# State-space layers, expert mixture, gated linear attention and windowed attention blocks

A Trainium2 kernel in raw Bass, and a series of changes to it. Each change is traced through the code, then its result is given.

One float32 SBUF arena is cut into views by `carve` and `keep`, and eight PSUM banks take the tensor engine's matmul and transpose outputs. Each of the five engines runs its own program, and named semaphores, many with counts computed from the layer number, order them. In the state-space part the scalar engine forms exponentials and sines, the vector and Pool engines build the powers and kernels of the next layer, the sync and scalar queues move operands into `tp` and `zu`, and the tensor engine multiplies. `Chain` counts waits between dependent instructions of one engine, also inside `Fori` loops. The expert mixture, linear attention and windowed attention with feed-forward follow on the same arena and banks.

## The inputs

The reference program's inputs, by name, type and shape:

~~~text
L0_attn_x: float32 [1, 2048, 128]
L0_attn_ln_w: float32 [4, 128]
L0_attn_ln_b: float32 [4, 128]
L0_attn_log_dt: float32 [4, 128]
L0_attn_A_re_log: float32 [4, 128, 32]
L0_attn_A_im: float32 [4, 128, 32]
L0_attn_C_re: float32 [4, 128, 32]
L0_attn_C_im: float32 [4, 128, 32]
L0_attn_D_skip: float32 [4, 128]
L0_attn_W_out: float32 [4, 256, 128]
L0_attn_b_out: float32 [4, 256]
L0_ffn_P_w: float32 [64, 128]
L0_ffn_U1: float32 [12, 64]
L0_ffn_U2: float32 [12, 64]
L0_ffn_U3: float32 [12, 64]
L0_ffn_W1: float32 [12, 512, 128]
L0_ffn_W2: float32 [12, 128, 512]
L0_ffn_b2: float32 [12, 128]
L0_c: float32 [1, 128]
L0_wmod: float32 [128, 768]
L1_attn_Wq: float32 [128, 128]
L1_attn_Wf: float32 [128, 128]
L1_attn_Wi: float32 [128, 128]
L1_attn_Wo: float32 [128, 128]
L1_ffn_wqkv: float32 [2, 128, 1536]
L1_ffn_q_scale: float32 [2, 64]
L1_ffn_k_scale: float32 [2, 64]
L1_ffn_wo: float32 [2, 512, 128]
L1_ffn_ln_g: float32 [2, 128]
L1_ffn_ln_b: float32 [2, 128]
L1_ffn_w1: float32 [2, 128, 682]
L1_ffn_b1: float32 [2, 682]
L1_ffn_w2: float32 [2, 341, 128]
L1_ffn_b2: float32 [2, 128]
L1_c: float32 [1, 128]
L1_wmod: float32 [128, 768]
~~~

## The kernel

This version passes the check below. Parts that the changes do not touch are left out, as marked.

~~~python
import math
from contextlib import ExitStack
import numpy as np
import concourse.bass as bass
from concourse import mybir
STAGE = "full"
F32 = mybir.dt.float32
ALU = mybir.AluOpType
ACT = mybir.ActivationFunctionType
AX = mybir.AxisListType
P = 128
N_TOK = 2048
TILES = N_TOK // P
BLOCKS = N_TOK // 512
EPS_LN = 1e-5
S4_LAYERS = 4
MODES = 32
GROUPS = P // MODES
HG = P // GROUPS
CHUNK = 64
CHUNKS = N_TOK // CHUNK
LOW = 16
HIGH = CHUNK // LOW
NEAR = LOW + HIGH
ONE = LOW - 2
N_EXP = NEAR + CHUNKS
MAGIC = 1.5 * 2.0 ** 23
# ... lines 28 to 30 left out
PIECES = 4
PIECE = HG // PIECES
EXPERTS, TOP, HIDDEN, ADDR = 12, 3, 512, 64
ROUTERS = 3
HID_CHUNKS = HIDDEN // P
LIN_HEADS, LIN_DIM = 16, 8
DEPTH, HEADS, HEAD_DIM, WINDOW = 2, 8, 64, 64
FF = int(P * 4 * 2 / 3)
FF_CHUNKS = [(0, P), (P, P), (2 * P, FF - 2 * P)]
KEYS = WINDOW + P
QK_SCALE = 8.0
MASKED = -1e30
# ... lines 43 to 54 left out
def window_mask():
    i = np.arange(P)[:, None] + WINDOW
    j = np.arange(KEYS)[None, :]
    return np.where((i < j) | (i > j + WINDOW), MASKED, 0.0).astype(np.float32)
def exponents():
    e = [LOW - 1 - b for b in range(LOW)] + [LOW * (HIGH - 1 - a) for a in range(HIGH)] + [CHUNK * c for c in range(CHUNKS)]
    return np.array(e, np.float32)
class Chain:
    def __init__(self, engine, semaphore):
        self.engine, self.semaphore = engine, semaphore
        self.n = self.base = self.seen = 0
    def mark(self, instruction):
        instruction.then_inc(self.semaphore, 1)
        self.seen += 1
        self.n = self.base + self.seen
    def wait(self):
        self.engine.wait_ge(self.semaphore, self.n)
    def link(self, instruction):
        self.mark(instruction)
        self.wait()
    def body(self, step, per_step):
        self.start, self.per_step = self.n, per_step
        self.base, self.seen = step * per_step + self.start, 0
        self.n = self.base
    def leave(self, steps):
        assert self.seen == self.per_step, (self.seen, self.per_step)
        self.n = self.base = self.start + steps * self.per_step
        self.seen = 0
def program(nc, dram, out, stage):
    ctx = ExitStack()
    with ctx:
        sems = {}
        def sem(name):
            if name not in sems:
                sems[name] = ctx.enter_context(nc.semaphore(name))
            return sems[name]
        ARENA = 53000
        arena = ctx.enter_context(nc.sbuf_tensor("arena", [P, ARENA], F32))
        bank = [ctx.enter_context(nc.psum_tensor(f"bank{i}", [P, 512], F32)) for i in range(8)]
        def carve(at, *dims, parts=P):
            n = int(np.prod(dims))
            assert at + n <= ARENA, (at, dims)
            v = arena[0:parts, at:at + n]
            if len(dims) == 2:
                v = v.rearrange("p (a b) -> p a b", a=dims[0])
            if len(dims) == 3:
                v = v.rearrange("p (a b c) -> p a b c", a=dims[0], b=dims[1])
            return v
        top = [0]
        def keep(*dims, parts=P):
            at = top[0]
            top[0] += int(np.prod(dims))
            return carve(at, *dims, parts=parts)
# ... lines 108 to 243 left out
        share_d = nc.dram_tensor("share_d", [ROUTERS * EXPERTS, N_TOK], F32, kind="Internal").ap()
        k_pad = nc.dram_tensor("k_pad", [P, 2 * CHUNK], F32, kind="Internal").ap()
        block = ctx.enter_context(nc.Block())
        LN_A, LN_B, LN_C, LN_D = 0, 1 + S4_LAYERS, 2 + S4_LAYERS, 3 + S4_LAYERS
        LN_S4, LN_FF = 1, 4 + S4_LAYERS
        def going_back(n):
            return n if isinstance(n, int) and n == LN_A else n - S4_LAYERS
        def ln_pe_tokens(pe, src, written=None, base=0):
            for b in range(BLOCKS):
                if written is not None:
                    pe.wait_ge(sem(written), base + b + 1)
                for t in range(4):
                    c = 4 * b + t
                    last = nc.tensor.transpose(bank[b][:, t * P:(t + 1) * P], src[:, c * P:(c + 1) * P], ident)
                last.then_inc(sem("ln_tokens"), 1)
        def ln_pe_back(pe, n, normed):
            for b in range(BLOCKS):
                pe.wait_ge(sem("ln_normed"), going_back(n) * BLOCKS + b + 1)
                for t in range(4):
                    c = 4 * b + t
                    last = nc.tensor.transpose(bank[4 + b][:, t * P:(t + 1) * P], normed[:, c, :], ident)
                last.then_inc(sem("ln_back"), 1)
        def ln_dve_stats(dve, n):
            for b in range(BLOCKS):
                dve.wait_ge(sem("ln_tokens"), n * BLOCKS + b + 1)
                for t in range(4):
                    c = 4 * b + t
                    nc.vector.bn_stats(stats[:, c, :], bank[b][:, t * P:(t + 1) * P]).then_inc(sem("ln_stats"), 1)
            dve.wait_ge(sem("ln_stats"), n * TILES + TILES)
            nc.vector.memset(turn_mark[:, 0:1], 0.0)
            for c in range(TILES):
                nc.vector.bn_aggr(mean_var[:, c, :], stats[:, c, :]).then_inc(sem("ln_aggr"), 1)
        def ln_dve(dve, n, normed):
            ln_dve_stats(dve, n)
            dve.wait_ge(sem("ln_rstd"), n + 1)
            for b in range(BLOCKS):
                for t in range(4):
                    c = 4 * b + t
                    last = nc.vector.tensor_scalar(normed[:, c, :], bank[b][:, t * P:(t + 1) * P],
                                                   mean_var[:, c, 0:1], rstd[:, c:c + 1],
                                                   ALU.subtract, ALU.mult)
                    if t == 3:
                        last.then_inc(sem("ln_normed"), 1)
        def ln_pool(pool, n):
            pool.wait_ge(sem("ln_aggr"), n * TILES + TILES)
            nc.gpsimd.tensor_tensor(var_eps, mean_var[:, :, 1], eps_col, ALU.add).then_inc(sem("ln_eps"), 1)
            pool.wait_ge(sem("ln_eps"), n + 1)
            nc.gpsimd.tensor_tensor(rstd, var_eps, neg_half, ALU.pow).then_inc(sem("ln_rstd"), 1)
        def ln_act(act, n, out_name, dst, scale, bias):
            for b in range(BLOCKS):
                act.wait_ge(sem("ln_back"), going_back(n) * BLOCKS + b + 1)
                nc.scalar.activation(dst[:, 512 * b:512 * b + 512], bank[4 + b][:, :], ACT.Identity,
                                     bias=bias, scale=scale).then_inc(sem(out_name), 1)
        def s4_dve_angles(dve, G):
            V = nc.vector
            dve.wait_ge(sem("s4_exps"), G + 1)
            V.scalar_tensor_tensor(dta[:, 0, :], exps[:, 1, :], -1.0, exps[:, 0, :], ALU.mult, ALU.mult)
            V.tensor_tensor(dta[:, 1, :], prm[:, 2, :], exps[:, 0, :], ALU.mult).then_inc(sem("s4_dta"), 1)
            dve.wait_ge(sem("s4_dta"), G + 1)
            V.tensor_tensor(mag, dta[:, 0, :].unsqueeze(2).to_broadcast([P, HG, NEAR]),
                            expo[:, 0:NEAR].unsqueeze(1).to_broadcast([P, HG, NEAR]), ALU.mult).then_inc(sem("s4_marg"), 1)
        def s4_dve_reduce(dve, chain, G):
            V = nc.vector
            link = chain.link
            dve.wait_ge(sem("s4_turns"), G + 1)
            for part in (TWO_PI_1, TWO_PI_2, TWO_PI_3):
                link(V.scalar_tensor_tensor(theta, turns, -part, theta, ALU.mult, ALU.add))
            V.tensor_scalar(theta, theta, 3.1415925, -3.1415925, ALU.min, ALU.max).then_inc(sem("s4_theta"), 1)
        def s4_dve_powers(dve, chain, G):
            V = nc.vector
            link = chain.link
            a_im, c_re, c_im = (prm[:, i, :] for i in (2, 3, 4))
            e_are = exps[:, 1, :]
            dve.wait_ge(sem("s4_sin"), G * 3 + 3)
            dve.wait_ge(sem("s4_mag"), G * 2 + 2)
            s0, s1, s2, s3, s4_, s5, s6, s7, cd_re, c2_im, c2_re, cd_im = small
            V.tensor_copy(s0, theta[:, :, ONE])
            V.tensor_tensor(anc_re, mag, cosn[:, :, 0:NEAR], ALU.mult)
            V.tensor_tensor(anc_im, mag, sn[:, :, 0:NEAR], ALU.mult).then_inc(sem("s4_anchors"), 1)
            dve.wait_ge(sem("s4_anchors"), G + 1)
            link(V.scalar_tensor_tensor(s1, mag[:, :, ONE], 1.0, tanh, ALU.add, ALU.mult))
            link(V.tensor_tensor(s1, s1, cosn[:, :, ONE], ALU.mult))
            link(V.scalar_tensor_tensor(s1, s0, -2.0, s1, ALU.mult, ALU.add))
            e_re, e_im = s1, anc_im[:, :, ONE]
            V.tensor_tensor(s2, e_are, e_are, ALU.mult)
            link(V.tensor_tensor(s3, a_im, a_im, ALU.mult))
            link(V.tensor_tensor(s2, s2, s3, ALU.add))
            link(V.reciprocal(s2, s2))
            V.tensor_tensor(s3, e_im, a_im, ALU.mult)
            V.tensor_tensor(s4_, e_re, e_are, ALU.mult)
            V.tensor_tensor(s5, e_im, e_are, ALU.mult)
            link(V.tensor_tensor(s6, e_re, a_im, ALU.mult))
            V.tensor_tensor(s3, s3, s4_, ALU.subtract)
            link(V.scalar_tensor_tensor(s5, s5, -1.0, s6, ALU.mult, ALU.subtract))
            V.scalar_tensor_tensor(s3, s3, 2.0, s2, ALU.mult, ALU.mult)
            link(V.scalar_tensor_tensor(s5, s5, 2.0, s2, ALU.mult, ALU.mult))
            V.tensor_tensor(s4_, c_re, s3, ALU.mult)
            V.tensor_tensor(s6, c_im, s5, ALU.mult)
            V.tensor_tensor(s7, c_re, s5, ALU.mult)
            link(V.tensor_tensor(s0, c_im, s3, ALU.mult))
            V.tensor_tensor(cd_re, s4_, s6, ALU.subtract).then_inc(sem("s4_cd"), 1)
            link(V.tensor_tensor(cd_im, s7, s0, ALU.add))
            dve.wait_ge(sem("s4_cd"), G + 1)
            w_re, w_im = anc_re[:, :, ONE], anc_im[:, :, ONE]
            V.tensor_tensor(s3, cd_re, w_re, ALU.mult)
            V.tensor_tensor(s4_, cd_im, w_im, ALU.mult)
            V.tensor_tensor(s5, cd_re, w_im, ALU.mult)
            link(V.tensor_tensor(s6, cd_im, w_re, ALU.mult))
            V.tensor_tensor(c2_re, s3, s4_, ALU.subtract)
            V.tensor_tensor(c2_im, s5, s6, ALU.add).then_inc(sem("s4_coef"), 1)
            dve.wait_ge(sem("s4_coef"), G + 1)
            V.tensor_tensor(four(pow_re), hi(anc_re), lo(anc_re), ALU.mult)
            link(V.tensor_tensor(four(k_re), hi(anc_im), lo(anc_im), ALU.mult))
            V.tensor_tensor(pow_re, pow_re, k_re, ALU.subtract).then_inc(sem("s4_pow_re"), 1)
            dve.wait_ge(sem("s4_pow_re"), G + 1)
            V.tensor_tensor(k_re, pow_re, c2_re.unsqueeze(2).to_broadcast([P, HG, CHUNK]), ALU.mult).then_inc(sem("s4_k_re"), 1)
        def s4_dve_layer(dve, chain, L, more):
            V = nc.vector
# ... lines 362 to 382 left out
            for k in range(PIECES):
                dve.wait_ge(sem("s4_in_ps"), L * PIECES + k + 1)
                last = V.transpose(glu_sig[:, 512 * k:512 * k + 512], bank[k][:, :])
            link(last)
            dve.wait_ge(sem("s4_phases"), L + 1)
            phi_c, phi_s = cosn[:, :, NEAR:N_EXP], sn[:, :, NEAR:N_EXP]
            in_re, in_im = states[:, :, 0, :], states[:, :, 1, :]
# ... lines 390 to 400 left out
            V.tensor_tensor(b_re[:, :, 0:c1], sa_, gr, ALU.mult)
            V.tensor_tensor(b_im[:, :, 0:c1], sb_, gi, ALU.mult)
            V.tensor_tensor(sa_, sa_, gi, ALU.mult)
            link(V.tensor_tensor(sb_, sb_, gr, ALU.mult))
            V.memset(u_re[:, :, 0], 0.0)
            V.memset(u_im[:, :, 0], 0.0)
            V.tensor_tensor(u_re[:, :, 1:CHUNKS], b_re[:, :, 0:c1], b_im[:, :, 0:c1], ALU.subtract)
            V.scalar_tensor_tensor(u_im[:, :, 1:CHUNKS], sa_, -1.0, sb_, ALU.mult, ALU.subtract).then_inc(sem("s4_u"), 1)
            if more:
                dve.wait_ge(sem("s4_pow_moved"), L * 128 + 128)
                s4_dve_powers(dve, chain, L + 1)
            dve.wait_ge(sem("s4_y"), L * PIECES + PIECES)
            V.transpose(yT, glu_sig).then_inc(sem("s4_yT"), 1)
            for b in range(BLOCKS):
                dve.wait_ge(sem("s4_sig"), L * BLOCKS + b + 1)
                sl = slice(512 * b, 512 * b + 512)
                link(V.scalar_tensor_tensor(glu_sig[:, sl], bank[4 + 2 * (b % 2)][:, :], b_out[:, 0:1],
                                            glu_sig[:, sl], ALU.add, ALU.mult))
                V.tensor_tensor(hT[:, sl], hT[:, sl], glu_sig[:, sl], ALU.add).then_inc(sem("s4_h"), 1)
        def s4_pe_layer(pe, L, first):
            T = nc.tensor
# ... lines 422 to 434 left out
            for k in range(PIECES):
                pe.wait_ge(sem("s4_back"), L * (HG // 2) + HG // 2 - 3 + k)
                T.matmul(bank[4 + k][0:GROUPS, :], sel[:, 0, :], k_re[:, PIECE * k:PIECE * (k + 1), :], start=True, stop=False)
                T.matmul(bank[4 + k][0:GROUPS, :], sel[:, 1, :], k_im[:, PIECE * k:PIECE * (k + 1), :], start=False, stop=True).then_inc(sem("s4_k_ps"), 1)
            pe.wait_ge(sem("s4_k_rows"), L * (PIECES + 1) + 1)
            pe.wait_ge(sem("s4_layer_in"), L * 64 + 64)
            T.matmul(bank[4][0:GROUPS, 0:HG], sel[:, 0, :], small[8], start=True, stop=False)
            T.matmul(bank[4][0:GROUPS, 0:HG], ident[0:GROUPS, 0:GROUPS], skip, start=False, stop=True).then_inc(sem("s4_k_ps"), 1)
            pe.wait_ge(sem("s4_z"), L + 1)
            pe.sem_inc(sem("pe_turn"), 1)
            for k in range(PIECES):
                for hh in range(PIECE * k, PIECE * (k + 1)):
                    for g in range(GROUPS):
                        last = T.matmul(bank[k][32 * g:32 * g + 32, 2 * MODES * (hh % PIECE):2 * MODES * (hh % PIECE + 1)],
                                        zu[0:CHUNK, HG * g + hh, :], back[:, hh, :, 32 * g:32 * g + 32], start=True, stop=True)
                last.then_inc(sem("s4_in_ps"), 1)
            pe.wait_ge(sem("s4_toep_in"), L * 16 * PIECES + 16 * PIECES)
            pe.wait_ge(sem("s4_pow_moved"), L * 128 + 128)
            pe.wait_ge(sem("s4_u_re_moved"), L * 64 + 64)
            pe.wait_ge(sem("s4_u_im_moved"), L * 64 + 64)
            pe.wait_ge(sem("s4_k_rows"), (L + 1) * (PIECES + 1))
            for k in range(PIECES):
                for hh in range(PIECE * k, PIECE * (k + 1)):
                    for g in range(GROUPS):
                        last = T.matmul(bank[4 + k][32 * g:32 * g + 32, CHUNK * (hh % PIECE):CHUNK * (hh % PIECE + 1)],
                                        zu[:, HG * g + hh, :], tp[:, HG * g + hh, :], start=True, stop=True)
                last.then_inc(sem("s4_y_ps"), 1)
            pe.wait_ge(sem("s4_y_ps"), (L + 1) * PIECES)
            pe.sem_inc(sem("s4_tp_free"), 1)
            pe.wait_ge(sem("s4_yT"), L + 1)
            for b in range(BLOCKS):
                if b >= 2:
                    pe.wait_ge(sem("s4_h"), L * BLOCKS + b - 1)
                rhs = yT.rearrange("p (i c) -> p c i", c=CHUNKS)[:, 8 * b:8 * b + 8, :]
                for k in range(2):
                    last = T.matmul(bank[4 + 2 * (b % 2) + k][:, :], w_out[:, k * P:(k + 1) * P], rhs, start=True, stop=True)
                last.then_inc(sem("s4_glu_ps"), 1)
        def s4_act_magnitudes(act, G):
            A = nc.scalar
            act.wait_ge(sem("s4_prm_in"), G * 16 + 16)
            A.activation(exps, prm[:, 0:2, :], ACT.Exp).then_inc(sem("s4_exps"), 1)
            act.wait_ge(sem("s4_dta"), G + 1)
            A.activation(tanh, dta[:, 0, :], ACT.Tanh, scale=0.5)
            act.wait_ge(sem("s4_marg"), G + 1)
            A.activation(mag, mag, ACT.Exp).then_inc(sem("s4_mag"), 1)
        def s4_act_decay(act, G):
            nc.scalar.activation(r_chunk, dta[:, 0, :], ACT.Exp, scale=float(CHUNK)).then_inc(sem("s4_mag"), 1)
        def s4_act_sines(act, G):
            A = nc.scalar
            act.wait_ge(sem("s4_theta"), G + 1)
            A.activation(sn, theta, ACT.Sin)
            A.activation(turns, theta, ACT.Sin, scale=0.5).then_inc(sem("s4_sin"), 1)
            act.wait_ge(sem("s4_sin"), G * 3 + 1)
            A.activation(theta, turns, ACT.Square).then_inc(sem("s4_sin"), 1)
            act.wait_ge(sem("s4_sin"), G * 3 + 2)
            A.activation(cosn, theta, ACT.Copy, scale=-2.0, bias=1.0).then_inc(sem("s4_sin"), 1)
        def s4_act_layer(act, L, more):
            A = nc.scalar
            if more:
                s4_act_magnitudes(act, L + 1)
            for q in range(HG // 2):
                act.wait_ge(sem("s4_back_ps"), L * (HG // 2) + q + 1)
                A.activation(back[:, 2 * q:2 * q + 2], bank[4 + q % 4][0:CHUNK, :].rearrange("p (a b c) -> p a b c", a=2, b=2), ACT.Copy).then_inc(sem("s4_back"), 1)
            for k in range(PIECES):
                act.wait_ge(sem("s4_k_ps"), L * (PIECES + 1) + k + 1)
                src = bank[4 + k][0:GROUPS, :].rearrange("p (a b) -> p a b", a=PIECE)
                A.activation(k_rows[:, PIECE * k:PIECE * (k + 1), 0:CHUNK - 1], src[:, :, 1:CHUNK], ACT.Copy).then_inc(sem("s4_k_rows"), 1)
            act.wait_ge(sem("s4_k_ps"), (L + 1) * (PIECES + 1))
            A.activation(k_rows[:, :, CHUNK - 1], bank[4][0:GROUPS, 0:HG], ACT.Copy).then_inc(sem("s4_k_rows"), 1)
            if more:
                act.wait_ge(sem("s4_phases"), L + 1)
                s4_act_decay(act, L + 1)
            act.wait_ge(sem("s4_u"), L + 1)
            for g in range(GROUPS):
                act.dma_start(zu[CHUNK + MODES:P, HG * g:HG * (g + 1), :], u_im[32 * g:32 * g + 32]).then_inc(sem("s4_u_im_moved"), 16)
            if more:
                s4_act_sines(act, L + 1)
            for k in range(PIECES):
                act.wait_ge(sem("s4_y_ps"), L * PIECES + k + 1)
                A.activation(y_act.rearrange("p i h -> p h i")[:, PIECE * k:PIECE * (k + 1), :],
                             bank[4 + k][:, :].rearrange("p (h i) -> p h i", i=CHUNK)[:, :, ::-1],
                             ACT.Gelu_apprx_tanh).then_inc(sem("s4_y"), 1)
            act.wait_ge(sem("s4_yT"), L + 1)
            for b in range(BLOCKS):
                act.wait_ge(sem("s4_glu_ps"), L * BLOCKS + b + 1)
                A.activation(glu_sig[:, 512 * b:512 * b + 512], bank[5 + 2 * (b % 2)][:, :],
                             ACT.Sigmoid, bias=b_out[:, 1:2]).then_inc(sem("s4_sig"), 1)
        def s4_pool_powers(pool, chain, G):
            G_ = nc.gpsimd
            pool.wait_ge(sem("s4_anchors"), G + 1)
            G_.tensor_tensor(four(pow_im), hi(anc_re), lo(anc_im), ALU.mult)
            chain.link(G_.tensor_tensor(four(k_im), hi(anc_im), lo(anc_re), ALU.mult))
            G_.tensor_tensor(pow_im, pow_im, k_im, ALU.add).then_inc(sem("s4_pow_im"), 1)
            pool.wait_ge(sem("s4_coef"), G + 1)
            pool.wait_ge(sem("s4_pow_im"), G + 1)
            G_.tensor_tensor(k_im, pow_im, small[9].unsqueeze(2).to_broadcast([P, HG, CHUNK]), ALU.mult).then_inc(sem("s4_k_im"), 1)
            cc = [P, HG, CHUNKS]
            phi_c, phi_s = cosn[:, :, NEAR:N_EXP], sn[:, :, NEAR:N_EXP]
            c2r, c2i = small[10].unsqueeze(2).to_broadcast(cc), small[9].unsqueeze(2).to_broadcast(cc)
            G_.tensor_tensor(decay[:, :, 1:CHUNKS], r_chunk.unsqueeze(2).to_broadcast([P, HG, CHUNKS - 1]),
                             ones.unsqueeze(1).to_broadcast([P, HG, CHUNKS - 1]), ALU.mult)
            G_.tensor_tensor(g_re, phi_c, c2r, ALU.mult)
            G_.tensor_tensor(g_im, phi_c, c2i, ALU.mult)
            G_.tensor_tensor(g_x, phi_s, c2i, ALU.mult)
            chain.link(G_.tensor_tensor(g_y, phi_s, c2r, ALU.mult))
            G_.tensor_tensor(g_re, g_re, g_x, ALU.subtract)
            G_.tensor_tensor(g_im, g_im, g_y, ALU.add).then_inc(sem("s4_phases"), 1)
        def s4_pool_angles(pool, chain, G):
            G_ = nc.gpsimd
            wide = [P, HG, N_EXP]
            def link(instruction):
                chain.link(instruction)
                pool.sem_inc(sem("pool_turn"), 1)
            pool.wait_ge(sem("s4_dta"), G + 1)
            link(G_.tensor_tensor(theta, dta[:, 1, :].unsqueeze(2).to_broadcast(wide),
                                  expo.unsqueeze(1).to_broadcast(wide), ALU.mult))
            link(G_.tensor_scalar(turns, theta, 1.0 / (2 * math.pi), MAGIC, ALU.mult, ALU.add))
            G_.tensor_scalar(turns, turns, MAGIC, None, ALU.subtract).then_inc(sem("s4_turns"), 1)
        lo = lambda t: t[:, :, 0:LOW].unsqueeze(2).to_broadcast([P, HG, HIGH, LOW])
        hi = lambda t: t[:, :, LOW:NEAR].unsqueeze(3).to_broadcast([P, HG, HIGH, LOW])
        four = lambda t: t.rearrange("p h (a b) -> p h a b", a=HIGH)
        g_x, g_y = (y.rearrange("p a b -> p (a b)")[:, 0:HG * CHUNKS].rearrange("p (h c) -> p h c", c=CHUNKS) for y in (theta, turns))
        def s4_layer_loads(sp, L):
            for dst, name in ((skip, "skip"), (ln_wb, "ln_wb"), (w_out, "w_out"), (b_out, "b_out")):
                sp.dma_start(dst, dram[name][L]).then_inc(sem("s4_layer_in"), 16)
        def s4_sp_layer(sp, L, more):
            whole = (lambda x: x) if isinstance(L, int) else sp.snap
            one, rows, k_out = whole(L + 1), whole((L + 1) * (PIECES + 1)), whole(L * 16 + 16)
            toep_in, h = whole(L * 16 * PIECES), whole(L * BLOCKS + BLOCKS)
            def turn():
                sp.sem_inc(sem("sp_turn"), 1)
            for name in ("s4_tp_free", "s4_pow_re", "s4_pow_im"):
                sp.wait_ge(sem(name), one)
                turn()
            for ri, src in ((0, pow_re), (1, pow_im)):
                for g in range(GROUPS):
                    at = CHUNK + MODES * ri
                    sp.dma_start(tp[at:at + MODES, HG * g:HG * (g + 1), :], src[32 * g:32 * g + 32]).then_inc(sem("s4_pow_moved"), 16)
            if more:
                for name in ("s4_coef",):
                    sp.wait_ge(sem(name), one)
                    turn()
                sp.dma_start(prm, dram["prm"][L + 1]).then_inc(sem("s4_prm_in"), 16)
            sp.wait_ge(sem("s4_k_rows"), rows)
            turn()
            sp.dma_start(k_pad[:, 0:CHUNK].rearrange("(g h) m -> g h m", g=GROUPS), k_rows).then_inc(sem("s4_k_out"), 16)
            sp.wait_ge(sem("s4_k_out"), k_out)
            turn()
            for g in range(GROUPS):
                src = bass.AP(tensor=k_pad.tensor, offset=g * HG * 2 * CHUNK, ap=[[1, CHUNK], [2 * CHUNK, HG], [1, CHUNK]])
                sp.dma_start(tp[0:CHUNK, HG * g:HG * (g + 1), :], src).then_inc(sem("s4_toep_in"), 16)
            sp.wait_ge(sem("s4_u"), one)
            turn()
            for g in range(GROUPS):
                sp.dma_start(zu[CHUNK:CHUNK + MODES, HG * g:HG * (g + 1), :], u_re[32 * g:32 * g + 32]).then_inc(sem("s4_u_re_moved"), 16)
            if more:
                sp.wait_ge(sem("s4_h"), h)
                turn()
                s4_layer_loads(sp, L + 1)
        def moe_act(act):
            A = nc.scalar
            ln_act(act, LN_B, "lnB_out", hT, one_plus[:, 4:5], mod[:, 3:4])
            act.wait_ge(sem("moe_shifted"), 1)
            A.activation(weight, logit, ACT.Exp).then_inc(sem("moe_exp"), 1)
            with act.Fori(0, BLOCKS) as b:
                for m in range(HID_CHUNKS):
                    act.wait_ge(sem("moe_h"), b * HID_CHUNKS + m + 1)
                    A.activation(hid[:, m, :], bank[m][:, :], ACT.Gelu).then_inc(sem("moe_hid"), 1)
        def moe_dve(dve, link):
            V = nc.vector
# ... lines 605 to 641 left out
        def moe_dve_blocks(dve, chain):
            V = nc.vector
# ... lines 644 to 671 left out
        def moe_pe(pe):
            T = nc.tensor
# ... lines 674 to 677 left out
            for b in range(BLOCKS):
                pe.wait_ge(sem("lnB_out"), b + 1)
                T.matmul(bank[b][0:ADDR, :], pw_sb, hT[:, 512 * b:512 * b + 512], start=True, stop=True).then_inc(sem("moe_addr_ps"), 1)
            half = TILES // 2
            for c in range(TILES):
# ... lines 683 to 695 left out
            with pe.Fori(0, BLOCKS) as b:
# ... lines 697 to 705 left out
                pe.wait_ge(sem("moe_x"), b + 1)
                T.matmul(bank[6][:, :], b2_sb, weightT[0:EXPERTS, bass.ts(b, 512)], start=True, stop=True).then_inc(sem("moe_b2_ps"), 1)
                pe.wait_ge(sem("moe_hid"), b * HID_CHUNKS + HID_CHUNKS)
                for e in range(EXPERTS):
# ... lines 710 to 715 left out
        def gla_act(act):
            A = nc.scalar
# ... lines 718 to 725 left out
            for b in range(BLOCKS):
                act.wait_ge(sem("gla_T_ps"), 2 * b + 2)
                sl = slice(512 * b, 512 * b + 512)
                A.activation(keepT[:, sl], bank[2 * b % 8 + 1][:, :], ACT.Copy)
                A.activation(kT[:, sl], bank[2 * b % 8 + 1][:, :], ACT.Copy, scale=-1.0, bias=1.0).then_inc(sem("gla_k"), 1)
        def gla_dve(dve, link):
            V = nc.vector
            ln_dve(dve, LN_C, gla_norm)
            for k in range(8):
                dve.wait_ge(sem("gla_logit_ps"), k + 1)
                V.tensor_reduce(neg_max[:, 2 * k:2 * k + 2, :].rearrange("p c j -> p (c j)"),
                                bank[k][:, :].rearrange("p (i d) -> p i d", i=4), AX.X, ALU.max,
                                negate=True).then_inc(sem("gla_max"), 1)
            for k in range(8):
                dve.wait_ge(sem("gla_exp"), k + 1)
# ... lines 741 to 764 left out
        def gla_pe(pe):
            T = nc.tensor
# ... lines 767 to 782 left out
            def values(v):
                for b in range(BLOCKS):
                    if v:
                        pe.wait_ge(sem("gla_kv"), BLOCKS * (v - 1) + b + 1)
                    T.matmul(bank[b][:, :], wi_sb[:, v, :], hT[:, 512 * b:512 * b + 512], start=True, stop=True).then_inc(sem("gla_v_ps"), 1)
            pe.wait_ge(sem("gla_q"), BLOCKS)
            pe.wait_ge(sem("gla_k"), BLOCKS)
# ... lines 790 to 801 left out
        PROJECTED = ((0, 1, 2), (3, 6, 7))
        def ff_act(act):
            A = nc.scalar
            ln_act(act, LN_D, "lnD_out", hT, one_plus[:, 10:11], mod[:, 9:10])
            with act.Fori(0, DEPTH) as L:
                for c in range(TILES + 1):
# ... lines 808 to 810 left out
                    if c < TILES:
                        q, k, v = PROJECTED[c % 2]
                        act.wait_ge(sem("ff_qk_ps"), L * TILES + c + 1)
                        if c >= 2:
                            act.wait_ge(sem("ff_norm2"), L * TILES + c - 1)
                        A.activation(squares[:, 2 * (c % 2)], bank[q][:, :], ACT.Square).then_inc(sem("ff_sq"), 1)
                        A.activation(squares[:, 2 * (c % 2) + 1], bank[k][:, :], ACT.Square).then_inc(sem("ff_sq"), 1)
                        act.wait_ge(sem("ff_v_ps"), L * TILES + c + 1)
# ... lines 819 to 826 left out
                def exponentials(c):
                    act.wait_ge(sem("at_bias"), L * TILES + c + 1)
                    first = WINDOW if c == 0 else 0
                    for h in range(HEADS):
                        i = HEADS * (c % 2) + h
                        A.activation(scores[:, i, first:KEYS], scores[:, i, first:KEYS], ACT.Exp,
                                     scale=row_scale[:, c % 2, h:h + 1], bias=row_bias[:, c % 2, h:h + 1],
                                     accum_out=row_sum[:, c % 2, h:h + 1]).then_inc(sem("at_exp"), 1)
# ... lines 835 to 858 left out
        def ff_dve(dve, chain):
            V = nc.vector
# ... lines 861 to 867 left out
            def shift(name):
                V.memset(sT[HEAD_DIM:P, 0:1], 0.0)
                V.tensor_copy(sT[0:HEAD_DIM, :], hT[0:HEAD_DIM, :])
                V.tensor_copy(sT[HEAD_DIM:P, 1:N_TOK], hT[HEAD_DIM:P, 0:N_TOK - 1]).then_inc(sem(name), 1)
            with dve.Fori(0, DEPTH) as L:
# ... lines 873 to 875 left out
                for c in range(TILES + 1):
                    i = c % 2
                    for j, dst in ((0, q_rot), (1, k_rot)):
                        if c < TILES:
                            dve.wait_ge(sem("ff_sq"), L * 2 * TILES + 2 * c + j + 1)
                            if c >= 2:
                                dve.wait_ge(sem("ff_qT_ps" if j == 0 else "ff_kT_ps"), L * TILES + c - 1)
                            src = bank[PROJECTED[i][j]]
                            row = scaled[:, 2 * j, c, :].unsqueeze(1).to_broadcast([P, HEADS, HEAD_DIM])
# ... lines 885 to 916 left out
                def inverse_sums(c):
                    dve.wait_ge(sem("at_exp"), L * HEADS * TILES + HEADS * (c + 1))
                    if c >= 2:
                        dve.wait_ge(sem("at_P"), L * TILES + c - 1)
                    V.reciprocal(row_inv[:, c % 2], row_sum[:, c % 2]).then_inc(sem("at_inv"), 1)
                def attended(b):
                    dve.wait_ge(sem("at_wo_ps"), L * BLOCKS + b + 1)
                    sl = slice(512 * b, 512 * b + 512)
                    V.tensor_tensor(hT[:, sl], hT[:, sl], bank[5][:, :], ALU.add).then_inc(sem("at_h"), 1)
# ... lines 926 to 967 left out
        def ff_pe(pe):
            T = nc.tensor
# ... lines 970 to 973 left out
            with pe.Fori(0, DEPTH) as L:
                pe.wait_ge(sem("ff_s"), L + 1)
                pe.wait_ge(sem("ff_wqkv_in"), L * 48 + 48)
                def project(c):
                    q, k, v = PROJECTED[c % 2]
                    if c >= 2:
                        pe.wait_ge(sem("ff_rot"), L * 2 * TILES + 2 * (c - 1))
                        pe.wait_ge(sem("ff_sq"), L * 2 * TILES + 2 * (c - 1))
                    x = sT[:, c * P:(c + 1) * P]
                    T.matmul(bank[q][:, :], x, wqkv_sb[:, 0:512], start=True, stop=True)
                    T.matmul(bank[k][:, :], x, wqkv_sb[:, 512:1024], start=True, stop=True).then_inc(sem("ff_qk_ps"), 1)
                    if c >= 2:
                        pe.wait_ge(sem("ff_v"), L * TILES + c - 1)
                    T.matmul(bank[v][:, :], x, wqkv_sb[:, 1024:1536], start=True, stop=True).then_inc(sem("ff_v_ps"), 1)
                project(0)
                for c in range(TILES + 1):
# ... lines 990 to 1011 left out
                def output():
                    for j in range(4):
                        last = T.matmul(bank[5][:, :], wo_sb[:, j, :], oT[:, j, :], start=(j == 0), stop=(j == 3))
                    last.then_inc(sem("at_wo_ps"), 1)
                def turn_probs(c, bk, pieces):
                    for j, piece in enumerate(pieces):
                        last = T.transpose(bank[bk][:, j * P:(j + 1) * P], piece, ident)
                    last.then_inc(sem("at_PT_ps"), 1)
# ... lines 1020 to 1062 left out
                for b in range(BLOCKS):
                    rhs = nT[:, 512 * b:512 * b + 512]
                    for i, (at, size) in enumerate(FF_CHUNKS):
# ... lines 1066 to 1069 left out
                        T.matmul(bank[2 * (k % 2) + 1][0:size, :], wf1_sb[:, FF + at:FF + at + size], rhs,
                                 start=True, stop=True).then_inc(sem("ff_ag_ps"), 1)
                    pe.wait_ge(sem("ff_act"), L * n * BLOCKS + n * (b + 1))
                    if b >= 2:
# ... lines 1074 to 1080 left out
        def _(sp):
            sp.dma_start(ident, dram["ident"]).then_inc(sem("consts_in"), 16)
            sp.dma_start(cond, dram["cond"]).then_inc(sem("consts_in"), 16)
            sp.dma_start(wmod_sb, dram["wmod"]).then_inc(sem("consts_in"), 16)
            sp.dma_start(xT, dram["xT"]).then_inc(sem("x_in"), 16)
            sp.dma_start(sel, dram["sel"]).then_inc(sem("s4_consts_in"), 16)
            sp.dma_start(expo, dram["expo"].to_broadcast([P, N_EXP])).then_inc(sem("s4_consts_in"), 16)
            sp.wait_ge(sem("zero_set"), 1)
            sp.dma_start(k_pad[:, CHUNK:2 * CHUNK], k_im[:, 0, :]).then_inc(sem("s4_zero_out"), 16)
            sp.dma_start(prm, dram["prm"][0]).then_inc(sem("s4_prm_in"), 16)
            s4_layer_loads(sp, 0)
            s4_sp_layer(sp, 0, more=True)
            with sp.Fori(1, S4_LAYERS - 1) as L:
                s4_sp_layer(sp, L, more=True)
            s4_sp_layer(sp, S4_LAYERS - 1, more=False)
            if stage != "s4d":
                sp.wait_ge(sem("x_s4"), BLOCKS)
                for dst, name in ((pw_sb, "pw"), (u_sb, "u"), (b2_sb, "b2")):
                    sp.dma_start(dst, dram[name]).then_inc(sem("moe_consts_in"), 16)
                sp.dma_start(w1_sb, dram["w1"]).then_inc(sem("moe_w1_in"), 16)
                sp.dma_start(w2_sb, dram["w2"]).then_inc(sem("moe_w2_in"), 16)
                sp.wait_ge(sem("moe_wT"), BLOCKS)
                sp.dma_start(share_d, weightT).then_inc(sem("moe_wT_out"), 16)
                sp.wait_ge(sem("moe_wT_out"), 16)
                with sp.Fori(0, BLOCKS) as b:
                    free = sp.snap(b + 1)
                    for r, (dst, name) in enumerate(((share1, "1"), (share2, "2"))):
                        sp.wait_ge(sem("moe_share_free" + name), free)
                        sp.sem_inc(sem("sp_turn"), 1)
                        rows = share_d[(r + 1) * EXPERTS:(r + 2) * EXPERTS, bass.ts(b, 512)]
                        sp.dma_start(dst, rows.partition_broadcast(P)).then_inc(sem("moe_share_in" + name), 16)
            if stage not in ("s4d", "moe"):
                sp.wait_ge(sem("moe_x"), BLOCKS + 1)
                for dst, name in ((wqf_sb, "wqf"), (wi_sb, "wi"), (wo8_sb, "wo8")):
                    sp.dma_start(dst, dram[name]).then_inc(sem("gla_w_in"), 16)
            if stage == "full":
                sp.wait_ge(sem("gla_x"), BLOCKS)
                sp.dma_start(mask_sb, dram["mask"]).then_inc(sem("ff_consts_in"), 16)
                with sp.Fori(0, DEPTH) as L:
                    one = sp.snap(L + 1)
                    sp.wait_ge(sem("ff_wqkv_free"), one)
                    sp.sem_inc(sem("sp_turn"), 1)
                    sp.dma_start(wqkv_sb, dram["wqkv"][L]).then_inc(sem("ff_wqkv_in"), 16)
                    sp.dma_start(qk_rows, dram["qk_rows"][L]).then_inc(sem("ff_wqkv_in"), 16)
                    sp.wait_ge(sem("ff_tables_free"), one)
                    sp.sem_inc(sem("sp_turn"), 1)
                    sp.dma_start(scaled, dram["tables"]).then_inc(sem("ff_wqkv_in"), 16)
                    sp.wait_ge(sem("ff_w_free"), one)
                    sp.sem_inc(sem("sp_turn"), 1)
                    for dst, name in ((wo_sb, "wo"), (wf1_sb, "wf1"), (wf2_sb, "wf2"), (cols, "cols")):
                        sp.dma_start(dst, dram[name][L]).then_inc(sem("ff_w_in"), 16)
            sp.wait_ge(sem("result"), BLOCKS)
            sp.dma_start(out.rearrange("o (c i) d -> i (o c) d", i=P), ff_norm).then_inc(sem("stored"), 16)
            sp.wait_ge(sem("stored"), 16)
        @block.gpsimd
        def _(pool):
# ... lines 1137 to 1140 left out
            ln_pool(pool, LN_A)
            chain = Chain(pool, sem("p_chain"))
            pool.wait_ge(sem("s4_consts_in"), 32)
            s4_pool_angles(pool, chain, 0)
            s4_pool_powers(pool, chain, 0)
            with pool.Fori(0, S4_LAYERS - 1) as L:
                chain.body(L, 4)
                ln_pool(pool, LN_S4 + L)
                s4_pool_angles(pool, chain, L + 1)
                pool.wait_ge(sem("s4_pow_moved"), L * 128 + 128)
                pool.wait_ge(sem("s4_u"), L + 1)
                s4_pool_powers(pool, chain, L + 1)
            chain.leave(S4_LAYERS - 1)
            ln_pool(pool, LN_S4 + S4_LAYERS - 1)
            if stage != "s4d":
                ln_pool(pool, LN_B)
            if stage not in ("s4d", "moe"):
                ln_pool(pool, LN_C)
                for v in range(LIN_DIM):
# ... lines 1160 to 1196 left out
                                                ALU.mult).then_inc(sem("at_P"), 1)
                    ln_pool(pool, LN_FF + L)
                chain.leave(DEPTH)
        @block.scalar
        def _(act):
            act.wait_ge(sem("consts_in"), 48)
            nc.scalar.activation(cond_sig, cond, ACT.Sigmoid).then_inc(sem("cond_sig"), 1)
            act.wait_ge(sem("mod_ready"), 1)
            s4_act_magnitudes(act, 0)
            s4_act_decay(act, 0)
            s4_act_sines(act, 0)
            ln_act(act, LN_A, "lnA_out", hT, one_plus[:, 1:2], mod[:, 0:1])
            with act.Fori(0, S4_LAYERS - 1) as L:
                s4_act_layer(act, L, more=True)
            s4_act_layer(act, S4_LAYERS - 1, more=False)
            if stage != "s4d":
                moe_act(act)
            if stage not in ("s4d", "moe"):
                gla_act(act)
            if stage == "full":
                ff_act(act)
            for b in range(BLOCKS):
                act.wait_ge(sem("result_ps"), b + 1)
                nc.scalar.activation(ff_norm[:, 4 * b:4 * b + 4, :], bank[b][:, :].rearrange("p (a b) -> p a b", a=4), ACT.Copy).then_inc(sem("result"), 1)
        @block.vector
        def _(dve):
            chain = Chain(dve, sem("v_chain"))
            link = chain.link
            V = nc.vector
# ... lines 1226 to 1246 left out
            s4_dve_layer(dve, chain, S4_LAYERS - 1, more=False)
            dve.wait_ge(sem("s4_h"), S4_LAYERS * BLOCKS)
            for b in range(BLOCKS):
                sl = slice(512 * b, 512 * b + 512)
# ... lines 1251 to 1259 left out
        def _(pe):
            T = nc.tensor
# ... lines 1262 to 1283 left out
            for b in range(BLOCKS):
                pe.wait_ge(sem(final), b + 1 + more)
                for t in range(4):
                    last = T.transpose(bank[b][:, t * P:(t + 1) * P], xT[:, (4 * b + t) * P:(4 * b + t + 1) * P], ident)
                last.then_inc(sem("result_ps"), 1)
S4_DVE_LINKS = 26
FF_DVE_LINKS = 32
def kernel(**inputs):
    import concourse.bacc as bacc
    from concourse.bass_utils import run_bass_kernel_spmd
    def arr(name):
        return np.ascontiguousarray(inputs[name])
    def modes(a):
        return a.reshape(S4_LAYERS, GROUPS, HG, MODES).transpose(0, 1, 3, 2).reshape(S4_LAYERS, P, HG)
# ... lines 1298 to 1349 left out
    for name, a in laid.items():
        a = np.ascontiguousarray(a)
        arrays[name + "_dram"] = a
        dram[name] = nc.dram_tensor(name + "_dram", a.shape, F32, kind="ExternalInput").ap()
    out = nc.dram_tensor("out_0_dram", (1, N_TOK, P), F32, kind="ExternalOutput").ap()
# ... lines 1355 to 1358 left out
~~~

## The check

Each version is built for the chip and then run in the instruction-level simulator with its race detector on. The run must end, and the outputs must be finite and agree with the reference within bounds. A version can fail by a data race (a PSUM bank conflict among them), a semaphore race, a deadlock, NaN or inf, wrong values, a read of memory that it has not written, or a refusal by the build. The simulator fills memory that was never written with NaN and refuses most reads of bytes that still belong to an earlier tile.

## Change 1, to the kernel above

~~~diff
--- before.py
+++ after.py
@@ -407,7 +407,7 @@
             V.tensor_tensor(u_re[:, :, 1:CHUNKS], b_re[:, :, 0:c1], b_im[:, :, 0:c1], ALU.subtract)
             V.scalar_tensor_tensor(u_im[:, :, 1:CHUNKS], sa_, -1.0, sb_, ALU.mult, ALU.subtract).then_inc(sem("s4_u"), 1)
             if more:
-                dve.wait_ge(sem("s4_pow_moved"), L * 128 + 128)
+                dve.wait_ge(sem("s4_pow_moved"), L * 32 + 32)
                 s4_dve_powers(dve, chain, L + 1)
             dve.wait_ge(sem("s4_y"), L * PIECES + PIECES)
             V.transpose(yT, glu_sig).then_inc(sem("s4_yT"), 1)
~~~

The change lowers the count of `s4_pow_moved` for which the vector engine waits before `s4_dve_powers(dve, chain, L + 1)`, from `L * 128 + 128` to `L * 32 + 32`. Two things are to be checked: whether every transfer out of `pow_re` for layer `L` has finished before `s4_dve_powers` rewrites `pow_re`, and whether the writes to `anc_re`, `anc_im` and `k_re` there follow the last reads of their old values.

Layer `L` issues eight transfers under `s4_pow_moved`, four out of `pow_re`, worth 128 in all; the vector wait now asks for 32 in layer 0 and, after that, for less than the earlier layers already gave. Behind them on the same sync queue comes `sp.dma_start(prm, dram["prm"][L + 1])`. The Trainium skill's page "DMA: Bandwidth & Descriptors" states that an engine's semaphore increment lands only after all earlier writes of that engine. Transfers of 32 partitions and the load of 128 each use 16 engines, so `s4_prm_in` at `G * 16 + 16`, with `G` equal to `L + 1`, proves the transfers ended. `s4_act_magnitudes` awaits that count before it raises `s4_mag`, and `s4_dve_powers` awaits `s4_mag` at `G * 2 + 2` before any write. `pow_re` is free of them.

The old `anc_re` and `anc_im` are read in `s4_pool_powers`, which ends by raising `s4_phases`; the vector engine awaits `L + 1` of it earlier in `s4_dve_layer`. The old `k_re` is read by matmuls counted in `s4_k_ps`, five per layer. The scalar engine awaits `(L + 1) * (PIECES + 1)` before `s4_act_decay`, which supplies the second `s4_mag` increment. Both orders hold.

Verdict: it passes the check.

Result: the version passed the check.

## Change 2, to the kernel above

~~~diff
--- before.py
+++ after.py
@@ -1147,7 +1147,7 @@
                 chain.body(L, 4)
                 ln_pool(pool, LN_S4 + L)
                 s4_pool_angles(pool, chain, L + 1)
-                pool.wait_ge(sem("s4_pow_moved"), L * 128 + 128)
+                pool.wait_ge(sem("s4_pow_moved"), L * 32 + 32)
                 pool.wait_ge(sem("s4_u"), L + 1)
                 s4_pool_powers(pool, chain, L + 1)
             chain.leave(S4_LAYERS - 1)
~~~

The change lowers the count of `s4_pow_moved` for which the Pool engine waits before `s4_pool_powers(pool, chain, L + 1)`, from `L * 128 + 128` to `L * 32 + 32`. Two things are to be checked: whether every transfer out of `pow_im` for layer `L` is ordered before `s4_pool_powers` rewrites it, and whether the wait on `s4_anchors` comes ahead of every write in that function.

Each layer sends four transfers out of `pow_re` and four out of `pow_im`, 16 per transfer, 128 per layer. The lowered Pool wait proves nothing about the `pow_im` four. `s4_pool_powers(pool, chain, L + 1)` then waits for `s4_anchors` at `G + 1`, which is `L + 2`. That semaphore rises once per call of `s4_dve_powers`, and the call for `L + 1` stands behind `dve.wait_ge(sem("s4_pow_moved"), L * 128 + 128)`. Transfers of layer `L + 1` need `s4_pow_re` at `L + 2`, raised later in that same call, so they cannot fill the count. All eight transfers of layer `L` are done when `s4_anchors` rises.

`pool.wait_ge(sem("s4_anchors"), G + 1)` is the first instruction of `s4_pool_powers`; the writes of `pow_im`, `k_im`, `decay`, `g_re`, `g_im`, `g_x` and `g_y` all follow it. The old `k_im` is read by matmuls that raise `s4_k_ps`. The scalar engine awaits all five before `s4_act_decay`, whose `s4_mag` increment the vector engine awaits ahead of `s4_anchors`. The Pool wait on `s4_u` is unchanged. Both places hold.

Verdict: it passes the check.

Result: the version passed the check.

## Change 3, to the kernel above

~~~diff
--- before.py
+++ after.py
@@ -294,6 +294,7 @@
                 act.wait_ge(sem("ln_back"), going_back(n) * BLOCKS + b + 1)
                 nc.scalar.activation(dst[:, 512 * b:512 * b + 512], bank[4 + b][:, :], ACT.Identity,
                                      bias=bias, scale=scale).then_inc(sem(out_name), 1)
+        CLOSE, FAR = slice(0, NEAR), slice(NEAR, N_EXP)
         def s4_dve_angles(dve, G):
             V = nc.vector
             dve.wait_ge(sem("s4_exps"), G + 1)
@@ -479,15 +480,15 @@
             A.activation(mag, mag, ACT.Exp).then_inc(sem("s4_mag"), 1)
         def s4_act_decay(act, G):
             nc.scalar.activation(r_chunk, dta[:, 0, :], ACT.Exp, scale=float(CHUNK)).then_inc(sem("s4_mag"), 1)
-        def s4_act_sines(act, G):
+        def s4_act_sines(act, G, which, done):
             A = nc.scalar
             act.wait_ge(sem("s4_theta"), G + 1)
-            A.activation(sn, theta, ACT.Sin)
-            A.activation(turns, theta, ACT.Sin, scale=0.5).then_inc(sem("s4_sin"), 1)
-            act.wait_ge(sem("s4_sin"), G * 3 + 1)
-            A.activation(theta, turns, ACT.Square).then_inc(sem("s4_sin"), 1)
-            act.wait_ge(sem("s4_sin"), G * 3 + 2)
-            A.activation(cosn, theta, ACT.Copy, scale=-2.0, bias=1.0).then_inc(sem("s4_sin"), 1)
+            A.activation(sn[:, :, which], theta[:, :, which], ACT.Sin)
+            A.activation(turns[:, :, which], theta[:, :, which], ACT.Sin, scale=0.5).then_inc(sem(done), 1)
+            act.wait_ge(sem(done), G * 3 + 1)
+            A.activation(theta[:, :, which], turns[:, :, which], ACT.Square).then_inc(sem(done), 1)
+            act.wait_ge(sem(done), G * 3 + 2)
+            A.activation(cosn[:, :, which], theta[:, :, which], ACT.Copy, scale=-2.0, bias=1.0).then_inc(sem(done), 1)
         def s4_act_layer(act, L, more):
             A = nc.scalar
             if more:
@@ -504,11 +505,11 @@
             if more:
                 act.wait_ge(sem("s4_phases"), L + 1)
                 s4_act_decay(act, L + 1)
+            if more:
+                s4_act_sines(act, L + 1, CLOSE, "s4_sin")
             act.wait_ge(sem("s4_u"), L + 1)
-            for g in range(GROUPS):
-                act.dma_start(zu[CHUNK + MODES:P, HG * g:HG * (g + 1), :], u_im[32 * g:32 * g + 32]).then_inc(sem("s4_u_im_moved"), 16)
             if more:
-                s4_act_sines(act, L + 1)
+                s4_act_sines(act, L + 1, FAR, "s4_sin_far")
             for k in range(PIECES):
                 act.wait_ge(sem("s4_y_ps"), L * PIECES + k + 1)
                 A.activation(y_act.rearrange("p i h -> p h i")[:, PIECE * k:PIECE * (k + 1), :],
@@ -554,15 +555,21 @@
         hi = lambda t: t[:, :, LOW:NEAR].unsqueeze(3).to_broadcast([P, HG, HIGH, LOW])
         four = lambda t: t.rearrange("p h (a b) -> p h a b", a=HIGH)
         g_x, g_y = (y.rearrange("p a b -> p (a b)")[:, 0:HG * CHUNKS].rearrange("p (h c) -> p h c", c=CHUNKS) for y in (theta, turns))
-        def s4_layer_loads(sp, L):
+        def s4_sp_layer(sp, L, first, more):
+            whole = (lambda x: x) if isinstance(L, int) else sp.snap
+            one, rows, k_out = whole(L + 1), whole((L + 1) * (PIECES + 1)), whole(L * 16 + 16)
+            toep_in, h = whole(L * 16 * PIECES), L if first else whole(L * BLOCKS)
+            def turn():
+                sp.sem_inc(sem("sp_turn"), 1)
+            if more:
+                sp.wait_ge(sem("s4_coef"), one)
+                turn()
+                sp.dma_start(prm, dram["prm"][L + 1]).then_inc(sem("s4_prm_in"), 16)
+            if not first:
+                sp.wait_ge(sem("s4_h"), h)
+                turn()
             for dst, name in ((skip, "skip"), (ln_wb, "ln_wb"), (w_out, "w_out"), (b_out, "b_out")):
                 sp.dma_start(dst, dram[name][L]).then_inc(sem("s4_layer_in"), 16)
-        def s4_sp_layer(sp, L, more):
-            whole = (lambda x: x) if isinstance(L, int) else sp.snap
-            one, rows, k_out = whole(L + 1), whole((L + 1) * (PIECES + 1)), whole(L * 16 + 16)
-            toep_in, h = whole(L * 16 * PIECES), whole(L * BLOCKS + BLOCKS)
-            def turn():
-                sp.sem_inc(sem("sp_turn"), 1)
             for name in ("s4_tp_free", "s4_pow_re", "s4_pow_im"):
                 sp.wait_ge(sem(name), one)
                 turn()
@@ -585,12 +592,10 @@
                 sp.dma_start(tp[0:CHUNK, HG * g:HG * (g + 1), :], src).then_inc(sem("s4_toep_in"), 16)
             sp.wait_ge(sem("s4_u"), one)
             turn()
-            for g in range(GROUPS):
-                sp.dma_start(zu[CHUNK:CHUNK + MODES, HG * g:HG * (g + 1), :], u_re[32 * g:32 * g + 32]).then_inc(sem("s4_u_re_moved"), 16)
-            if more:
-                sp.wait_ge(sem("s4_h"), h)
-                turn()
-                s4_layer_loads(sp, L + 1)
+            for ri, src in ((0, u_re), (1, u_im)):
+                for g in range(GROUPS):
+                    at = CHUNK + MODES * ri
+                    sp.dma_start(zu[at:at + MODES, HG * g:HG * (g + 1), :], src[32 * g:32 * g + 32]).then_inc(sem("s4_u_moved"), 16)
         def moe_act(act):
             A = nc.scalar
             ln_act(act, LN_B, "lnB_out", hT, one_plus[:, 4:5], mod[:, 3:4])
@@ -1088,11 +1093,10 @@
             sp.wait_ge(sem("zero_set"), 1)
             sp.dma_start(k_pad[:, CHUNK:2 * CHUNK], k_im[:, 0, :]).then_inc(sem("s4_zero_out"), 16)
             sp.dma_start(prm, dram["prm"][0]).then_inc(sem("s4_prm_in"), 16)
-            s4_layer_loads(sp, 0)
-            s4_sp_layer(sp, 0, more=True)
+            s4_sp_layer(sp, 0, first=True, more=True)
             with sp.Fori(1, S4_LAYERS - 1) as L:
-                s4_sp_layer(sp, L, more=True)
-            s4_sp_layer(sp, S4_LAYERS - 1, more=False)
+                s4_sp_layer(sp, L, first=False, more=True)
+            s4_sp_layer(sp, S4_LAYERS - 1, first=False, more=False)
             if stage != "s4d":
                 sp.wait_ge(sem("x_s4"), BLOCKS)
                 for dst, name in ((pw_sb, "pw"), (u_sb, "u"), (b2_sb, "b2")):
@@ -1204,7 +1208,8 @@
             act.wait_ge(sem("mod_ready"), 1)
             s4_act_magnitudes(act, 0)
             s4_act_decay(act, 0)
-            s4_act_sines(act, 0)
+            s4_act_sines(act, 0, CLOSE, "s4_sin")
+            s4_act_sines(act, 0, FAR, "s4_sin_far")
             ln_act(act, LN_A, "lnA_out", hT, one_plus[:, 1:2], mod[:, 0:1])
             with act.Fori(0, S4_LAYERS - 1) as L:
                 s4_act_layer(act, L, more=True)
~~~

The change splits `s4_act_sines` into `CLOSE` and `FAR` column ranges with separate semaphores, moves the `u_im` transfers to the sync queue under `s4_u_moved`, and loads each layer's weights at the start of `s4_sp_layer`. Two things are to be checked: whether readers of the `FAR` columns of `sn` and `cosn` are ordered after `s4_sin_far`, and whether every semaphore `s4_pe_layer` awaits before reading `zu` reaches its count.

`NEAR` is 20 and `N_EXP` is 52, so `FAR` is columns 20 to 51. For layer 0 the scalar engine runs `s4_act_decay`, then the `CLOSE` sines, which bring `s4_sin` to 3, then the `FAR` sines under `s4_sin_far`. `s4_pool_powers` reads `cosn[:, :, NEAR:N_EXP]` as `phi_c`. Besides those of `chain`, its waits are `s4_anchors`, `s4_coef` and its own `s4_pow_im`. The first two come from `s4_dve_powers`, which waits for `s4_sin` at 3 and `s4_mag` at 2. Both counts are complete before the `FAR` activations have run. Pool can reach `G_.tensor_tensor(g_re, phi_c, c2r, ALU.mult)` while the `FAR` Copy into `cosn` is outstanding: an unordered read after a write.

There is a second fault. `s4_pe_layer` still awaits `s4_u_re_moved` and `s4_u_im_moved` at `L * 64 + 64`, while the diff deletes the transfers that raise them and counts in `s4_u_moved`. That stall is met later: those transfers follow `s4_u`, which the vector engine raises after awaiting `s4_phases`, and Pool raises `s4_phases` only after reading `phi_c`.

Verdict: it fails with a data race.

Result: the version failed with a data race.

~~~text
RaceCondition: Single-core race (core 0)
READ(arena) without proper synchronization with prior op WRITE(arena) which is Activation instruction #13, but this READ is only synchronized with Activation instructions through #9.
Prior Instruction I-834 : ACT Activation wait:S[s4_sin_far]>=2 out=[dt.float32@arena_set+45208:[[53000, 128], [52, 32], [1, 32]]] in=[dt.float32@arena_set+40216:[[53000, 128], [52, 32], [1, 32]], 1, -2, 0] func=ActivationFunctionType.Copy  update:S[s4_sin_far]++1
Current Instruction I-338 :  PL TensorTensor out=[dt.float32@arena_set+49220:[[53000, 128], [1, 1024]]] in=[dt.float32@arena_set+45208:[[53000, 128], [52, 32], [1, 32]], dt.float32@arena_set+49156:[[53000, 128], [1, 32], [0, 32]]] op=AluOpType.mult 
~~~
